# Vision transformer block: token mixing, delta-rule scan and routed experts

A Trainium2 kernel in raw Bass, and a series of changes to it. Each change is traced through the code, then its result is given.

The kernel gives each engine its own program, ordered by counting semaphores, and keeps matmul results in the eight banks of `ps`. After a batched front part, the Vector engine runs a recurrence over `T` = 257 steps on `S`, while GpSimd multiplies each state by its query into a ring `qS` of 16 slots and sums the ring, eight steps at a time, into `kq[:, 1]`. The attention output is then normalised, projected by `attn_out`, added to `h`, normalised again into `x2` and scored against eight experts, with the stages of different batches overlapped. Ranks within each expert come from matmuls with `before16` and `ones16`; GpSimd scatters the rows of `x2` to their places in `expert_in` and zero rows follow each expert's last pair. Tiles of 128 rows then pass through the expert matmuls, are scattered to `pair_out`, and are combined with the gates into `out`.

## The inputs

The reference program's inputs, by name, type and shape:

~~~text
x: float32 [8, 64, 256, 4]
cls_tok: float32 [1, 1, 256]
L0_tok_Wq_w: float32 [64, 64]
L0_tok_Wq_b: float32 [64]
L0_tok_Wk_w: float32 [64, 64]
L0_tok_Wk_b: float32 [64]
L0_tok_Wv_w: float32 [64, 64]
L0_tok_Wv_b: float32 [64]
L0_tok_w_bias: float32 [256, 256]
L0_tok_out_w: float32 [256, 256]
L0_tok_out_b: float32 [256]
L0_tok_ln_g: float32 [256]
L0_tok_ln_b: float32 [256]
L0_tok_local_mask: bool [256, 256]
L0_attn_Wq: float32 [256, 256]
L0_attn_Wk: float32 [256, 256]
L0_attn_Wv: float32 [256, 256]
L0_attn_Wb: float32 [16, 256]
L0_attn_Wo: float32 [256, 256]
L0_attn_conv_q: float32 [256, 4]
L0_attn_conv_k: float32 [256, 4]
L0_attn_conv_v: float32 [256, 4]
L0_attn_o_norm_w: float32 [16]
L0_ffn_Wg: float32 [8, 256]
L0_ffn_W1: float32 [8, 512, 256]
L0_ffn_W2: float32 [8, 512, 256]
L0_ffn_W3: float32 [8, 256, 512]
~~~

## The kernel

This version passes the check below. Parts that the changes do not touch are left out, as marked.

~~~python
from contextlib import ExitStack
import concourse.bass as bass
from concourse import mybir
F32 = mybir.dt.float32
I32 = mybir.dt.int32
U32 = mybir.dt.uint32
BF16 = mybir.dt.bfloat16
U8 = mybir.dt.uint8
ALU = mybir.AluOpType
ACT = mybir.ActivationFunctionType
AX = mybir.AxisListType.X
ds = bass.ds
P = 128
B, F, L, H, D = 8, 64, 256, 4, 64
C = H * F
T = L + 1
NH, HD = 16, C // 16
TAPS = 4
RING = 16
PART = RING // 2
E, FF, TOPK = 8, 512, 2
CJ = C // P
FJ = FF // P
TT = L // P
NTILE = B * TT + 1
PAIRS = B * T * TOPK
NT = (PAIRS + E * (P - 1)) // P
WORK = 5360 + HD * T
ROW = C + 2
REGION = B * T + P
EPS_LN = 1e-5
EPS = 1e-6
SEED = 0x5F3759DF
PEEL = 4
class Steps:
    def __init__(self, eng, sem):
        self.eng, self.sem, self.base, self.n = eng, sem, 0, 0
    def mark(self, ins):
        ins.then_inc(self.sem, 1)
        self.n += 1
        return self.base + self.n
    def link(self, ins):
        self.eng.wait_ge(self.sem, self.mark(ins))
    def turn(self, base, i, per):
        self.base, self.n = base + i * per, 0
class Batch:
    def __init__(self, n, half, slot):
        self.n, self.half, self.slot = n, half, slot
def pair(i):
    return Batch(2 * i + 2, i + 1, 0), Batch(2 * i + 3, i + 1, 1), Batch(2 * i + 1, i, 1)
def around(i):
    return [Batch(2 * i + k, i + k // 2, k % 2) for k in range(2, 6)]
def six(i):
    return [Batch(4 * i + k, 2 * i + k // 2, k % 2) for k in range(3, 9)]
def fixed(n):
    return Batch(n, n // 2, n % 2)
def vit_block(nc, x_ch, x_tok, cls_tok, tWq, tWk, tWv, tbq, tbk, tbv, w_bias, mask, out_w, out_b, ln_g, ln_b,
              aWq, aWk, aWv, aWb, aWo, conv_q, conv_k, conv_v, o_norm, Wg, W1, W2, W3, out):
    with ExitStack() as ctx:
        def sb(name, shape, dt=F32):
            return ctx.enter_context(nc.sbuf_tensor(name, shape, dt))
        def sem(name):
            return ctx.enter_context(nc.semaphore(name))
        expert_in = nc.dram_tensor("expert_in", [E * REGION, ROW], F32).ap()
        pair_out = nc.dram_tensor("pair_out", [TOPK * (NTILE * P + 1), C], F32).ap()
# ... lines 66 to 115 left out
        def lent(at, shape):
            n = 1
            for s in shape:
                n *= s
            names = "abcd"[:len(shape)]
            return spare[:, at:at + n].rearrange("p (%s) -> p %s" % (" ".join(names), " ".join(names)),
                                                 **{k: s for k, s in zip(names, shape)})
# ... lines 123 to 140 left out
        S = cut(4896, [HD, HD])
        u = cut(5152, [HD])
        pairs = wqkv[:, 0:2, :, :].rearrange("p w j (m d) -> p (w j m d)", d=HD)[:, 0:PART * HD * 8].rearrange(
            "p (t m d) -> p t m d", t=PART, m=HD)
        fours = wqkv[:, 2, :, :].rearrange("p j c -> p (j c)").rearrange("p (t m d) -> p t m d", t=PART, m=HD)
        eights = outw[:, 0, :].rearrange("p (t m d) -> p t m d", t=PART, m=HD)
        oT = cut(0, [2, CJ, T])
        oTc = cut(1100, [CJ, B])
        x2T = cut(2048, [CJ, TT, P])
        zero_rows = outw[:, :, :].rearrange("p j c -> p (j c)")[:, 0:ROW]
        xs = cut(4096, [2, ROW])
        xsT = cut(4612, [2, C])
# ... lines 153 to 155 left out
        ys = cut(7684, [2, C])
        got = cut(0, [NTILE, TOPK, C])
        stats = sb("stats", [P, 2, 2, 6])
        mv = sb("mv", [P, 2, TT, 2])
# ... lines 160 to 163 left out
        cst = sb("cst", [P, 10])
        scores = sb("scores", [P, NTILE, E])
        top = sb("top", [P, NTILE, 8])
        topi = sb("topi", [P, NTILE, 8], U32)
        topf = sb("topf", [P, NTILE, TOPK])
        iota_e = sb("iota_e", [P, E])
        iota_t = sb("iota_t", [P, NT])
        hot = sb("hot", [P, TOPK, NTILE, E])
        hots = sb("hots", [P, 2, TT, E], BF16)
        before16 = sb("before16", [P, P], BF16)
        ones16 = sb("ones16", [P, P], BF16)
        region = sb("region", [P, E])
        row_p = sb("row_p", [P, 1])
        token2 = sb("token2", [P, NTILE])
        tot = sb("tot", [P, B + 2, E])
        count = sb("count", [P, E])
        ntile_f = sb("ntile_f", [P, E])
        start = sb("start", [P, E + 1])
        place = sb("place", [P, TT, E])
        pick = sb("pick", [P, TOPK, TT, E])
        slotf = sb("slotf", [P, TOPK, TT])
        slot = sb("slot", [P, TOPK, NTILE], U32)
        zslotf = sb("zslotf", [P, E])
        zslot = sb("zslot", [P, E], U32)
        gate = sb("gate", [P, TOPK, NTILE])
        gexp = sb("gexp", [P, NTILE])
        cmp = sb("cmp", [P, NT, E])
        full = sb("full", [P, E, NT])
        tile_row = sb("tile_row", [P, NT, E])
        sel = sb("sel", [P, NT, E])
        row_f = sb("row_f", [P, NT])
        row_i = sb("row_i", [P, NT], I32)
        other = sb("other", [P, 2])
        pair_id = sb("pair_id", [P, 2], U32)
        etab_f = sb("etab_f", [P, NT])
        etab = sb("etab", [P, NT], I32)
        ps = ctx.enter_context(nc.psum_tensor("ps", [P, 8, 512], F32))
        kvp = [ps[:, n, :].rearrange("p (j c) -> p j c", j=CJ) for n in range(2)]
        qp = ps[:, 2, :].rearrange("p (j l) -> p j l", j=CJ)
        ndp = [ps[:, 3 + n, :].rearrange("p (w l) -> p w l", w=2) for n in range(2)]
        outp = ps[:, 5, :].rearrange("p (t c) -> p t c", t=TT)
        trp = ps[:, 5, :].rearrange("p (j t) -> p j t", j=CJ)
        clp = ps[:, 7, 0:CJ * B].rearrange("p (j b) -> p j b", j=CJ)
        ld_small = sem("ld_small")
        ld_attn = sem("ld_attn")
        ld_ffn = sem("ld_ffn")
        ld_down = sem("ld_down")
        zslot_ready = sem("zslot_ready")
        near_step = sem("near_step")
        near_ready = sem("near_ready")
        place_ready = sem("place_ready")
        other_ready = sem("other_ready")
        pair_ready = sem("pair_ready")
        x_loaded = [sem(f"x_loaded{s}") for s in range(2)]
        pool_const = sem("pool_const")
        blocks0 = sem("blocks0")
        ew_ready = sem("ew_ready")
        wm_ready = sem("wm_ready")
# ... lines 222 to 295 left out
        N_SMALL, N_ATTN, N_FFN = 0, 0, 0
# ... lines 297 to 319 left out
        N_SMALL, N_ATTN = 16 * (len(small_loads) + len(plain_loads)), 16 * len(attn_loads)
# ... lines 321 to 324 left out
        N_FFN = 16 * len(ffn_loads)
        def ge(eng, s, v):
            if not (isinstance(v, int) and v <= 0):
                eng.wait_ge(s, v)
        def apart(eng, s, v):
            if not isinstance(v, int):
                v = eng.to_reg(v)
                eng.wait_ge(ld_small, N_SMALL)
            eng.wait_ge(s, v)
        block = ctx.enter_context(nc.Block())
        @block.sync
        def _(sp):
            def load_x(b):
                sp.dma_start(xT[:, b.slot, :, :], x_ch[ds(b.n, 1), :, :].rearrange("o (a p) l -> p (o a) l", p=P)
                             ).then_inc(x_loaded[b.slot], 16)
                sp.dma_start(xtok[:, b.slot, :, :], x_tok[ds(b.n, 1), :, :].rearrange("o (a p) c -> p (o a) c", p=P)
                             ).then_inc(x_loaded[b.slot], 16)
# ... lines 342 to 350 left out
            def reload_x(b):
                ge(sp, q_ready, b.n - 1)
                ge(sp, h_taken, b.n - 1)
                load_x(b)
            reload_x(fixed(2))
            for b in range(B):
                if b + 3 < B:
                    reload_x(fixed(b + 3))
                for n in range(6):
                    w, m = n // 2, n % 2
                    at = b * NH + m * (P // HD)
                    dst = vL[at:at + P // HD, :, :] if w == 2 else kq[at:at + P // HD, 1 - w, :, :]
                    sp.wait_ge(act_ready, 6 * b + n + 1)
                    sp.dma_start(dst, act_[:, n % 3, :]).then_inc(relay[n % 3], 16)
# ... lines 365 to 368 left out
            for b in range(B):
# ... lines 370 to 372 left out
                    sp.wait_ge(p_ready, b - 1)
                    sp.wait_ge(oc_ready, b - 1)
                for m in range(CJ):
                    at = b * NH + m * (P // HD)
                    sp.dma_start(oT[:, b % 2, m, :], kq[at:at + P // HD, 1, :, :]).then_inc(oT_loaded[b % 2], 16)
            for s in range(2):
                sp.wait_ge(oT_loaded[s], 32 * (B // 2))
            for e in range(E):
                sp.dma_start(w3[:, e, :, :], W3[e].rearrange("(a p) c -> p a c", p=P)).then_inc(ld_down, 16)
            sp.wait_ge(etab_ready, 1)
            sp.wait_ge(scattered, 16 * (TOPK * NTILE + E))
            def load_tile(j):
                row = sp.value_load(row_i[0:1, ds(j.n, 1)], min_val=0, max_val=E * REGION - P)
                sp.dma_start(xs[:, j.slot, :], expert_in[ds(row, P), :]).then_inc(xs_loaded[j.slot], 16)
            load_tile(fixed(0))
            load_tile(fixed(1))
            with sp.Fori(0, (NT - 2) // 2) as i:
                for j in pair(i)[:2]:
                    sp.wait_ge(xst_ready, j.n - 1)
                    sp.wait_ge(pair_ready, j.n - 1)
                    load_tile(j)
            for s in range(2):
                sp.wait_ge(ys_stored[s], 16 * (NT // 2))
            flat = pair_out[:, :].rearrange("(t k) c -> t (k c)", k=TOPK)
            for b in range(B):
                at = 1 + TT * P * b
                sp.dma_start(got[:, TT * b:TT * (b + 1), :, :].rearrange("p n k c -> p n (k c)"),
                             flat[at:at + TT * P, :].rearrange("(n p) c -> p n c", p=P)).then_inc(got_loaded[b], 16)
            sp.dma_start(got[0:B, NTILE - 1, :, :].rearrange("p k c -> p (k c)"),
                         flat[1 + TT * P * B:1 + TT * P * B + B, :]).then_inc(got_loaded[B], 16)
            for b in range(B + 1):
# ... lines 404 to 407 left out
                else:
                    sp.dma_start(out[:, 0, :], h[0:B, NTILE - 1, :]).then_inc(stored, 16)
            sp.wait_ge(stored, 16 * (B + 1))
        @block.gpsimd
        def _(pool):
            st = Steps(pool, pool_step)
            nc.gpsimd.memset(bdq[:, :], 0.0).then_inc(blocks0, 1)
            nc.gpsimd.memset(bdkv[:, :, :], 0.0).then_inc(blocks0, 1)
            nc.gpsimd.memset(eps_ln[:, :], EPS_LN).then_inc(pool_const, 1)
            nc.gpsimd.memset(ones[:, :], 1.0).then_inc(pool_const, 1)
            st.link(nc.gpsimd.memset(ident[:, :], 0.0))
            nc.gpsimd.affine_select(out=ident[:, :], in_=ident[:, :], compare_op=ALU.not_equal, fill=1.0,
                                    base=0, pattern=[[-1, P]], channel_multiplier=1).then_inc(pool_const, 1)
            st.link(nc.gpsimd.memset(before[:, :], 1.0))
            nc.gpsimd.affine_select(out=before[:, :], in_=before[:, :], compare_op=ALU.is_gt, fill=0.0,
                                    base=0, pattern=[[1, P]], channel_multiplier=-1).then_inc(pool_const, 1)
            nc.gpsimd.iota(iota_e[:, :], pattern=[[1, E]], base=0, channel_multiplier=0,
                           allow_small_or_imprecise_dtypes=True).then_inc(pool_const, 1)
            nc.gpsimd.iota(iota_t[:, :], pattern=[[1, NT]], base=0, channel_multiplier=0,
                           allow_small_or_imprecise_dtypes=True).then_inc(pool_const, 1)
            nc.gpsimd.iota(region[:, :], pattern=[[REGION, E]], base=0, channel_multiplier=0,
                           allow_small_or_imprecise_dtypes=True).then_inc(pool_const, 1)
            nc.gpsimd.iota(row_p[:, :], pattern=[[0, 1]], base=0, channel_multiplier=1,
                           allow_small_or_imprecise_dtypes=True).then_inc(pool_const, 1)
            st.link(nc.gpsimd.iota(token2[:, :], pattern=[[TOPK * P, NTILE]], base=TOPK, channel_multiplier=TOPK,
                                   allow_small_or_imprecise_dtypes=True))
            pool.wait_ge(pool_const, 4)
            nc.gpsimd.tensor_copy(before16[:, :], before[:, :]).then_inc(pool_const, 1)
            nc.gpsimd.tensor_copy(ones16[:, :], ones[:, :]).then_inc(pool_const, 1)
            def newton(y, v, t, ready):
                st.link(nc.gpsimd.tensor_tensor(t, y, y, ALU.mult))
                step = st.mark(nc.gpsimd.tensor_tensor(t, v, t, ALU.mult))
                apart(pool, pool_step, step)
                st.link(nc.gpsimd.tensor_scalar(t, t, -0.5, 1.5, ALU.mult, ALU.add))
                nc.gpsimd.tensor_tensor(y, y, t, ALU.mult).then_inc(ready, 1)
            def rsqrt(number, n=TT, rows=P):
                v, y, t = newv[0:rows, 0:n], rstd[0:rows, 0, 0:n], newt[0:rows, 0:n]
                apart(pool, var_ready, number + 1)
                step = st.mark(nc.gpsimd.tensor_scalar(v, mv[0:rows, 0, 0:n, 1], EPS_LN, None, ALU.add))
                apart(pool, pool_step, step)
                st.link(nc.gpsimd.tensor_scalar(y.bitcast(I32), v.bitcast(I32), -0.5, float(SEED), ALU.mult, ALU.add))
                for k in range(3):
                    st.link(nc.gpsimd.tensor_tensor(t, y, y, ALU.mult))
                    step = st.mark(nc.gpsimd.tensor_tensor(t, v, t, ALU.mult))
                    apart(pool, pool_step, step)
                    st.link(nc.gpsimd.tensor_scalar(t, t, -0.5, 1.5, ALU.mult, ALU.add))
                    last = nc.gpsimd.tensor_tensor(y, y, t, ALU.mult)
# ... lines 455 to 457 left out
            def mix(b):
                pool.wait_ge(x_loaded[b.slot], 32 * b.half + 32)
                nc.gpsimd.tensor_tensor(xtok[:, b.slot, :, :], xtok[:, b.slot, :, :],
                                        outb[:, :].unsqueeze(1).to_broadcast([P, TT, C]),
                                        ALU.add).then_inc(xb_ready, 1)
                for lt in range(2):
                    pool.wait_ge(ek_ready, 2 * b.n + (lt + 1))
                    nc.gpsimd.tensor_tensor(
                        ekv[:, b.slot, lt, 0, :].rearrange("p (j c) -> p j c", j=CJ),
                        ekv[:, b.slot, lt, 1, :].rearrange("p (j c) -> p j c", j=CJ),
                        kvb[:, lt, :, P:2 * P], ALU.mult).then_inc(ekv_ready, 1)
            def turn(b, prev):
                if b is not None:
                    mix(b)
                if prev is not None:
                    rsqrt(2 * prev.n + 1)
                    rsqrt(2 * prev.n + 2)
            pool.wait_ge(ld_small, N_SMALL)
            rsqrt(0, 1, B)
            turn(fixed(0), None)
# ... lines 478 to 487 left out
            turn(None, fixed(B - 1))
            pool.wait_ge(beta_ready, 1)
            for s in range(3):
                pool.wait_ge(relay[s], 16 * 2 * B)
            nc.gpsimd.tensor_tensor(vL, vL, betaL[:, :].unsqueeze(1).to_broadcast([P, HD, T]),
                                    ALU.mult).then_inc(v_ready, 1)
            for n in range(2):
                pool.wait_ge(root_near, n + 1)
                newton(root[:, :], sumsq[:, :], roott[:, :], root_ready)
            G = nc.gpsimd.tensor_tensor
            def read_S(t, n):
                apart(pool, scan_step, 8 * t + 8)
                q_t = kq[:, 1, :, ds(t, 1)].rearrange("p d o -> p (o d)")
                G(qS[:, n % RING, :, :], S, q_t.unsqueeze(1).to_broadcast([P, HD, HD]), ALU.mult).then_inc(q_read, 1)
            def sum_piece(t, n):
                at = (n + PART) % RING // PART * PART
                k = n % PART
                if k == 0:
                    pool.wait_ge(q_read, t)
                elif k < PART - 1:
                    pool.wait_ge(summed, t - PART)
                else:
                    apart(pool, summed, t - PART)
                if k < 4:
                    x, y = slice(at + 2 * k, at + 2 * k + 2), slice(2 * k, 2 * k + 2)
                    last = G(pairs[:, y], qS[:, x, :, 0:8], qS[:, x, :, 8:16], ALU.add)
                elif k < 6:
                    y = slice(4 * k - 16, 4 * k - 12)
                    last = G(fours[:, y], pairs[:, y, :, 0:4], pairs[:, y, :, 4:8], ALU.add)
                elif k == 6:
                    last = G(eights, fours[:, :, :, 0:2], fours[:, :, :, 2:4], ALU.add)
                else:
                    o = kq[:, 1, :, ds(t - (2 * PART - 1), PART)].rearrange("p m t -> p t m")
                    last = G(o, eights[:, :, :, 0], eights[:, :, :, 1], ALU.add)
                last.then_inc(summed, 1)
            for t in range(RING):
                read_S(t, t)
                if t >= PART:
                    sum_piece(t, t)
            with pool.Fori(0, T // RING - 1) as i:
                for n in range(RING):
                    read_S(i * RING + (n + RING), n)
                    sum_piece(i * RING + (n + RING), n)
            read_S(T - 1, 0)
            for k in range(PART):
                sum_piece(T - 1 + k, k)
            pool.wait_ge(q_read, T)
            pool.wait_ge(summed, T - 1)
            st.link(G(pairs[:, 0], qS[:, 0, :, 0:8], qS[:, 0, :, 8:16], ALU.add))
            st.link(G(fours[:, 0], pairs[:, 0, :, 0:4], pairs[:, 0, :, 4:8], ALU.add))
            st.link(G(eights[:, 0], fours[:, 0, :, 0:2], fours[:, 0, :, 2:4], ALU.add))
            G(kq[:, 1, :, T - 1], eights[:, 0, :, 0], eights[:, 0, :, 1], ALU.add).then_inc(o_done, 1)
            pool.wait_ge(root_near, 3)
            newton(root[:, :], sumsq[:, :], roott[:, :], root_ready)
            st.link(nc.gpsimd.tensor_copy(x2[:, :, C], token2[:, :]))
            st.link(nc.gpsimd.memset(zero_rows, 0.0))
            def refine(b):
                rows, w = (P, TT) if b < B else (B, 1)
                v = newv[0:rows, 0:w]
                pool.wait_ge(var_ready, 2 * B + 2 + b)
                st.link(nc.gpsimd.tensor_scalar(v, mv[0:rows, b % 2, 0:w, 1], EPS_LN, None, ALU.add))
                pool.wait_ge(near_ready, b + 1)
                newton(rstd[0:rows, b % 2, 0:w], v, newt[0:rows, 0:w], rstd_ready)
            for b in range(B + 4):
                if b < B:
                    pool.wait_ge(oT_loaded[b % 2], 32 * (b // 2 + 1))
                    nc.gpsimd.tensor_copy(oTc[:, :, b], oT[:, b % 2, :, 0]).then_inc(oc_ready, 1)
                if b <= B:
                    refine(b)
                if b >= 3:
                    pool.wait_ge(slot_ready, b - 2)
                    for n in range(TT * (b - 3), min(TT * (b - 2), NTILE)):
                        rows = P if n < NTILE - 1 else B
                        for k in range(TOPK):
                            nc.gpsimd.indirect_dma_start(
                                out=expert_in, out_offset=bass.IndirectOffsetOnAxis(ap=slot[0:rows, k, n:n + 1], axis=0),
                                in_=x2[0:rows, n, :], in_offset=None).then_inc(scattered, 16)
            pool.wait_ge(zslot_ready, 1)
            for e in range(E):
                nc.gpsimd.indirect_dma_start(
                    out=expert_in, out_offset=bass.IndirectOffsetOnAxis(ap=zslot[:, e:e + 1], axis=0),
                    in_=zero_rows, in_offset=None).then_inc(scattered, 16)
            def results_out(j):
                ge(pool, ys_stored[1 - j.slot], 16 * (j.half + j.slot))
                apart(pool, ys_ready, j.n + 1)
                nc.gpsimd.indirect_dma_start(
                    out=pair_out, out_offset=bass.IndirectOffsetOnAxis(ap=pair_id[:, j.slot:j.slot + 1], axis=0),
                    in_=ys[:, j.slot, :], in_offset=None).then_inc(ys_stored[j.slot], 16)
            results_out(fixed(0))
            results_out(fixed(1))
            with pool.Fori(0, (NT - 2) // 2) as i:
                for j in pair(i)[:2]:
                    results_out(j)
        @block.scalar
        def _(act):
            def near_root(n):
                act.wait_ge(norm_step, n + 1)
                nc.scalar.activation(root[:, :], sumsq[:, :], ACT.Ln).then_inc(act_step, 1)
                act.wait_ge(act_step, n + 2)
                nc.scalar.activation(root[:, :], root[:, :], ACT.Exp, scale=-0.5).then_inc(root_near, 1)
# ... lines 588 to 603 left out
            def mix_back(b):
                act.wait_ge(tr_ready, b.n + 1)
                nc.scalar.copy(x1T[:, :, ds(b.n, 1), 1:T].rearrange("p j o t -> p j (o t)"), trp
                               ).then_inc(x1T_ready, 1)
# ... lines 608 to 615 left out
            def unit_out(b, n):
                act.wait_ge(conv_ready, 6 * b.n + (n + 1))
                ge(act, relay[n % 3], 32 * b.n + 16 * (n // 3))
                nc.scalar.activation(act_[:, n % 3, :], conv[:, n % 3, :], ACT.Silu).then_inc(act_ready, 1)
            def beta_out(b):
                act.wait_ge(qkv_ready, 7 * b.n + 7)
                ge(act, brelay[b.slot], 16 * b.half)
                nc.scalar.copy(bet[0:NH, b.slot, :], ps[0:NH, 6 + b.slot, 0:T]).then_inc(taken, 1)
# ... lines 624 to 653 left out
            for s in range(3):
                act.wait_ge(relay[s], 16 * 2 * B)
            nc.scalar.activation(squares, kq[:, 0, :, :], ACT.Square).then_inc(sq_ready, 1)
            near_root(0)
            nc.scalar.activation(squares, kq[:, 1, :, :], ACT.Square).then_inc(sq_ready, 1)
            near_root(1)
            act.wait_ge(v_ready, 1)
            def put_v(t, n):
                ge(act, scan_step, 8 * t - 12 if n >= 2 else 0)
                nc.scalar.copy(prod[:, n % 2, :, HD:HD + 1], vL[:, :, ds(t, 1)]).then_inc(bv_put, 1)
            put_v(0, 0)
            put_v(1, 1)
            with act.Fori(0, (T - 2) // 2) as i:
                for n in (2, 3):
                    put_v(i * 2 + n, n)
            put_v(T - 1, 2)
            act.wait_ge(o_done, 1)
            nc.scalar.activation(squares, kq[:, 1, :, :], ACT.Square).then_inc(o_sq, 1)
            near_root(2)
            def near_rsqrt(b):
                rows, w = (P, TT) if b < B else (B, 1)
                act.wait_ge(var_ready, 2 * B + 2 + b)
                y = rstd[0:rows, b % 2, 0:w]
                nc.scalar.activation(y, mv[0:rows, b % 2, 0:w, 1], ACT.Ln, bias=eps_ln[0:rows, 0:1]
                                     ).then_inc(near_step, 1)
                act.wait_ge(near_step, b + 1)
                nc.scalar.activation(y, y, ACT.Exp, scale=-0.5).then_inc(near_ready, 1)
# ... lines 681 to 693 left out
            def transposed_in(j):
                act.wait_ge(xst_ready, j.n + 1)
                ge(act, gt_ready, j.n - 1)
                nc.scalar.copy(xsT[:, j.slot, :], ps[:, 4, 0:C]).then_inc(xsT_ready, 1)
            def silu(j):
                act.wait_ge(up_ready, j.n + 1)
                ge(act, hid_ready, j.n)
                nc.scalar.activation(sil, ps[:, j.slot, :], ACT.Silu).then_inc(sil_ready, 1)
            def transposed_hidden(j):
                act.wait_ge(ht_ready, j.n + 1)
                ge(act, y2_ready, j.n - 1)
                nc.scalar.copy(hidT[:, j.slot, :], ps[:, 5, :]).then_inc(hidT_ready, 1)
            def result(j):
                act.wait_ge(y2_ready, j.n + 1)
                ge(act, ys_stored[j.slot], 16 * j.half)
                nc.scalar.copy(ys[:, j.slot, :], ps[:, 6, 0:C]).then_inc(ys_ready, 1)
# ... lines 710 to 730 left out
        def _(dve):
            st = Steps(dve, dve_step)
            V = nc.vector
# ... lines 734 to 742 left out
            def normed(number, dst, src, n, rows=P, s=0):
                dve.wait_ge(rstd_ready, number + 1)
                for t in range(n):
                    last = V.tensor_scalar(dst(t), src(t), mv[0:rows, s, t, 0:1], rstd[0:rows, s, t:t + 1],
                                           ALU.subtract, ALU.mult)
                return last
            def layer_norm(number, dst, src, n, rows=P):
                variance(src, n, rows)
                return normed(number, dst, src, n, rows)
# ... lines 752 to 754 left out
            V.tensor_tensor(ew[:, :, :], ew[:, :, :], wmask[:, :, :], ALU.mult).then_inc(wm_ready, 1)
            layer_norm(0, lambda t: x1c[0:B, :], lambda t: h[0:B, NTILE - 1, :], 1, B).then_inc(c_ready, 1)
            def keys_values(b):
                for lt in range(2):
# ... lines 759 to 777 left out
            def first_variance(b):
                dve.wait_ge(h_ready, b.n + 1)
                dve.wait_ge(xb_ready, b.n + 1)
                V.tensor_tensor(hs[:, :, :], outp, xtok[:, b.slot, :, :], ALU.add).then_inc(h_taken, 1)
                dve.wait_ge(h_taken, b.n + 1)
                variance(lambda t: hs[:, t, :], TT)
            def h_tile(b, t):
                return h[:, ds(2 * b.n + t, 1), :].rearrange("p o c -> p (o c)")
# ... lines 786 to 794 left out
            def second_norm(b):
                ge(dve, tr_ready, b.n - 1)
                normed(2 * b.n + 2, lambda t: x1[:, b.slot, t, :], lambda t: h_tile(b, t), TT).then_inc(x1_ready, 1)
# ... lines 798 to 849 left out
            for n, (r, scale) in enumerate(((rk, 1.0), (rq, HD ** -0.5))):
                dve.wait_ge(sq_ready, n + 1)
                ge(dve, root_ready, n)
                V.tensor_reduce(sumsq[:, :], squares.rearrange("p d t -> p t d"), AX, ALU.add).then_inc(sum_ready, 1)
                dve.wait_ge(sum_ready, n + 1)
                V.tensor_scalar(sumsq[:, :], sumsq[:, :], EPS * EPS, None, ALU.max).then_inc(norm_step, 1)
# ... lines 856 to 868 left out
            def step(t, n, first=False):
                bk_t = nbk[:, :, ds(t, 1)].rearrange("p d o -> p (o d)")
                k_t = kq[:, 0, :, ds(t, 1)].rearrange("p d o -> p (o d)")
                for i, m in enumerate(halves):
                    if not first:
                        dve.wait_ge(scan_step, 8 * t + (i - 1))
                    V.tensor_tensor(prod[:, n, m, 0:HD], S[:, m, :], bk_t.unsqueeze(1).to_broadcast(wide),
                                    ALU.mult).then_inc(scan_step, 1)
                dve.wait_ge(bv_put, t + 1)
                for i, m in enumerate(halves):
                    dve.wait_ge(scan_step, 8 * t + (i + 1))
                    V.tensor_reduce(u[:, m], prod[:, n, m, :], AX, ALU.add).then_inc(scan_step, 1)
                for i, m in enumerate(halves):
                    dve.wait_ge(scan_step, 8 * t + (i + 3))
                    V.tensor_tensor(outer[:, m, :], u[:, m].unsqueeze(2).to_broadcast(wide),
                                    k_t.unsqueeze(1).to_broadcast(wide), ALU.mult).then_inc(scan_step, 1)
                if not first:
                    dve.wait_ge(q_read, t)
                for i, m in enumerate(halves):
                    dve.wait_ge(scan_step, 8 * t + (i + 5))
                    V.tensor_tensor(S[:, m, :], S[:, m, :], outer[:, m, :], ALU.add).then_inc(scan_step, 1)
            step(0, 0, True)
            with dve.Fori(0, (T - 1) // RING) as i:
                for k in range(RING):
                    step(i * RING + (k + 1), (k + 1) % 2)
            dve.wait_ge(o_sq, 1)
            st.link(V.tensor_reduce(sumsq[:, :], squares.rearrange("p d t -> p t d"), AX, ALU.add))
            st.link(V.tensor_tensor(sumsq[:, :], sumsq[:, :], rq[:, :], ALU.mult))
            st.link(V.tensor_tensor(sumsq[:, :], sumsq[:, :], rq[:, :], ALU.mult))
            V.tensor_scalar(sumsq[:, :], sumsq[:, :], 1.0 / HD, EPS, ALU.mult, ALU.add).then_inc(norm_step, 1)
            dve.wait_ge(root_ready, 3)
            st.link(V.tensor_tensor(root[:, :], root[:, :], rq[:, :], ALU.mult))
            V.tensor_tensor(kq[:, 1, :, :], kq[:, 1, :, :], root[:, :].unsqueeze(1).to_broadcast([P, HD, T]),
                            ALU.mult).then_inc(o_ready, 1)
            V.tensor_scalar(wo[:, :, :], wo[:, :, :], onw[:, 0:1], None, ALU.mult).then_inc(wo_ready, 1)
# ... lines 904 to 910 left out
            def norm(b):
                rows, w = (P, TT) if b < B else (B, 1)
                normed(2 * B + 1 + b, lambda t: x2[0:rows, 2 * b + t, 0:C], lambda t: h[0:rows, 2 * b + t, :], w, rows,
                       b % 2).then_inc(x2_ready, 1)
            def best(b):
# ... lines 916 to 926 left out
                dve.wait_ge(dve_step, last)
                st.link(V.tensor_copy(topf[0:rows, tiles, :], topi[0:rows, tiles, 0:TOPK]))
                for k in range(TOPK):
                    last = st.mark(V.tensor_tensor(hot[0:rows, k, tiles, :],
                                                   topf[0:rows, tiles, k:k + 1].to_broadcast([rows, w, E]),
# ... lines 932 to 939 left out
            def slots(b):
                rows, w = (P, TT) if b < B else (B, 1)
                tiles = slice(2 * b, 2 * b + w)
                bank = ps[:, 6 + b % 2, 0:(TT + 1) * E].rearrange("p (t e) -> p t e", e=E)
                dve.wait_ge(rank_ready, b + 1)
                V.tensor_tensor(place[:, 0:w, :], bank[:, 0:w, :],
                                tot[:, b, :].unsqueeze(1).to_broadcast([P, w, E]), ALU.add).then_inc(place_ready, 1)
                V.tensor_tensor(tot[:, b + 1, :], tot[:, b, :], bank[:, TT, :], ALU.add).then_inc(place_ready, 1)
                dve.wait_ge(place_ready, 2 * b + 2)
                last = st.mark(V.tensor_tensor(pick[0:rows, :, 0:w, :], hot[0:rows, :, tiles, :],
                                               place[0:rows, 0:w, :].unsqueeze(1).to_broadcast([rows, TOPK, w, E]),
                                               ALU.mult))
                dve.wait_ge(dve_step, last)
                st.link(V.tensor_reduce(slotf[0:rows, :, 0:w], pick[0:rows, :, 0:w, :], AX, ALU.add))
                V.tensor_copy(slot[0:rows, :, tiles], slotf[0:rows, :, 0:w]).then_inc(slot_ready, 1)
            V.memset(top[:, NTILE - 1, :], 0.0)
            dve.wait_ge(pool_const, 10)
            st.link(V.tensor_copy(tot[:, 0, :], region[:, :]))
            dve.wait_ge(o_ready, 1)
            for b in range(B + 4):
                if b <= B:
                    residual(b)
                if 1 <= b <= B + 1:
                    norm(b - 1)
                if 2 <= b <= B + 2:
                    best(b - 2)
                if b >= 3:
                    slots(b - 3)
            last_tot = tot[:, B + 1, :]
            st.link(V.tensor_scalar(zslotf[:, :], last_tot, row_p[:, 0:1], None, ALU.add))
            V.tensor_copy(zslot[:, :], zslotf[:, :]).then_inc(zslot_ready, 1)
            st.link(V.tensor_tensor(count[:, :], last_tot, region[:, :], ALU.subtract))
            st.link(V.tensor_scalar(ntile_f[:, :], count[:, :], 1.0 / P, None, ALU.mult))
            st.link(V.tensor_tensor(full[:, :, :], ntile_f[:, :].unsqueeze(2).to_broadcast([P, E, NT]),
                                    iota_t[:, :].unsqueeze(1).to_broadcast([P, E, NT]), ALU.is_gt))
            st.link(V.tensor_reduce(ntile_f[:, :], full[:, :, :], AX, ALU.add))
            st.link(V.memset(start[:, 0:1], 0.0))
            for e in range(E):
                st.link(V.tensor_tensor(start[:, e + 1:e + 2], start[:, e:e + 1], ntile_f[:, e:e + 1], ALU.add))
            def by_tile(v):
                return v.unsqueeze(1).to_broadcast([P, NT, E])
# ... lines 981 to 983 left out
            dve.wait_ge(dve_step, step)
            st.mark(V.tensor_reduce(etab_f[:, :], cmp[:, :, :], AX, ALU.add))
            st.mark(V.tensor_tensor(sel[:, :, 0:E - 1], cmp[:, :, 0:E - 1], cmp[:, :, 1:E], ALU.subtract))
            st.link(V.tensor_copy(sel[:, :, E - 1], cmp[:, :, E - 1]))
# ... lines 988 to 990 left out
            st.link(V.tensor_tensor(tile_row[:, :, :], tile_row[:, :, :], sel[:, :, :], ALU.mult))
            st.mark(V.tensor_reduce(row_f[:, :], tile_row[:, :, :], AX, ALU.add))
            st.link(V.tensor_scalar(etab_f[:, :], etab_f[:, :], -1.0, None, ALU.add))
            st.mark(V.tensor_copy(row_i[:, :], row_f[:, :]))
# ... lines 995 to 1000 left out
            def pairs_of(j):
                dve.wait_ge(xs_loaded[j.slot], 16 * j.half + 16)
                V.tensor_tensor(other[:, j.slot:j.slot + 1], xs[:, j.slot, C + 1:C + 2], etab_f[:, ds(j.n, 1)],
                                ALU.not_equal).then_inc(other_ready, 1)
                dve.wait_ge(other_ready, j.n + 1)
# ... lines 1006 to 1008 left out
            def gated(j):
                pairs_of(j)
                dve.wait_ge(sil_ready, j.n + 1)
                dve.wait_ge(gt_ready, j.n + 1)
                ge(dve, ht_ready, j.n - 1)
                V.tensor_tensor(hid[:, j.slot, :], sil, ps[:, 2 + j.slot, :], ALU.mult).then_inc(hid_ready, 1)
# ... lines 1015 to 1028 left out
                    last = V.scalar_tensor_tensor(out=h[0:rows, n, :], in0=got[0:rows, n, 1, :],
                                                  scalar=gate[0:rows, 1, n:n + 1], in1=h[0:rows, n, :],
                                                  op0=ALU.mult, op1=ALU.add)
                    if n < 2 * b + w - 1:
                        st.mark(last)
                last.then_inc(fin_ready, 1)
        @block.tensor
        def _(pe):
            mm = nc.tensor.matmul
            pe.wait_ge(pool_const, 10)
            pe.wait_ge(c_ready, 1)
            for j in range(CJ):
                last = nc.tensor.transpose(clp[:, j, :], x1c[0:B, j * P:(j + 1) * P], ident[0:B, 0:B])
            last.then_inc(c_ready, 1)
            pe.wait_ge(ld_small, N_SMALL)
            def front(b):
                pe.wait_ge(x_loaded[b.slot], 32 * b.half + 32)
                for lt in range(2):
                    ge(pe, kvb_ready, 2 * b.n + (lt - 1))
                    for j in range(CJ):
                        last = mm(kvp[lt][:, j, :], xT[:, b.slot, j, lt * P:(lt + 1) * P],
                                  bdkv[:, :, :].rearrange("p w c -> p (w c)"), start=True, stop=True)
                    last.then_inc(kv_ready, 1)
                ge(pe, eq_ready, b.n)
                for j in range(CJ):
                    last = mm(qp[:, j, :], bdq[:, :], xT[:, b.slot, j, :], start=True, stop=True)
                last.then_inc(q_ready, 1)
            def sums(b):
# ... lines 1057 to 1119 left out
            turn(None, None, fixed(B - 1), None)
            def attn_out(b):
                if b < B:
                    pe.wait_ge(oT_loaded[b % 2], 32 * (b // 2 + 1))
                else:
                    pe.wait_ge(oc_ready, B)
                ge(pe, x2_ready, b - 1)
                rows, w = (P, TT) if b < B else (B, 1)
                for t in range(w):
                    for m in range(CJ):
                        lhsT = oT[:, b % 2, m, 1 + t * P:1 + (t + 1) * P] if b < B else oTc[:, m, :]
                        last = mm(ps[0:rows, b % 2, t * C:(t + 1) * C], lhsT, wo[:, m, :],
                                  start=(m == 0), stop=(m == CJ - 1))
                last.then_inc(p_ready, 1)
            def score(b):
                rows, w = (P, TT) if b < B else (B, 1)
                pe.wait_ge(x2_ready, b + 1)
                ge(pe, x2T_ready, b - 1)
                for t in range(w):
                    for j in range(CJ):
                        last = nc.tensor.transpose(
                            ps[:, 2 + b % 2, :].rearrange("p (j t r) -> p j t r", j=CJ, t=TT)[:, j, t, 0:rows],
                            x2[0:rows, 2 * b + t, j * P:(j + 1) * P], ident[0:rows, 0:rows])
                last.then_inc(t2_ready, 1)
                pe.wait_ge(x2T_ready, b + 1)
                ge(pe, sc_taken, b - 1)
                for t in range(w):
                    for j in range(CJ):
                        last = mm(ps[0:rows, 4 + b % 2, t * E:(t + 1) * E], x2T[:, j, t, 0:rows], wg[:, j, :],
                                  start=(j == 0), stop=(j == CJ - 1))
                last.then_inc(sc_ready, 1)
            def ranks(b):
                w = TT if b < B else 1
                pe.wait_ge(hot_ready, b + 1)
                ge(pe, place_ready, 2 * b - 2)
                bank = ps[:, 6 + b % 2, 0:(TT + 1) * E].rearrange("p (t e) -> p t e", e=E)
                for t in range(w):
                    for m in range(t):
                        mm(bank[:, t, :], ones16[:, :], hots[:, b % 2, m, :], start=(m == 0), stop=False)
                    mm(bank[:, t, :], before16[:, :], hots[:, b % 2, t, :], start=(t == 0), stop=True)
                for t in range(w):
                    last = mm(bank[:, TT, :], ones16[:, :], hots[:, b % 2, t, :], start=(t == 0), stop=(t == w - 1))
                last.then_inc(rank_ready, 1)
            pe.wait_ge(wo_ready, 1)
            for b in range(B + 3):
                if b <= B:
                    attn_out(b)
                if 1 <= b <= B + 1:
                    score(b - 1)
                if b >= 2:
                    ranks(b - 2)
            pe.wait_ge(etab_ready, 1)
            pe.wait_ge(ld_ffn, N_FFN)
            pe.wait_ge(ld_down, 16 * E)
            def expert(n):
                return pe.value_load(etab[0:1, ds(n, 1)], min_val=0, max_val=E - 1)
            def rows_in(j):
                pe.wait_ge(xs_loaded[j.slot], 16 * j.half + 16)
                ge(pe, xsT_ready, j.n)
                for c in range(CJ):
                    last = nc.tensor.transpose(ps[:, 4, c * P:(c + 1) * P], xs[:, j.slot, c * P:(c + 1) * P], ident[:, :])
                last.then_inc(xst_ready, 1)
            def up(j, e, w, bank, s, taken):
                ge(pe, taken, j.n - 1)
                for c in range(CJ):
                    last = mm(ps[:, bank + j.slot, :], xsT[:, j.slot, c * P:(c + 1) * P],
                              w[:, ds(e, 1), c, :].rearrange("p o f -> p (o f)"), start=(c == 0), stop=(c == CJ - 1))
                last.then_inc(s, 1)
            def turn_hidden(j):
                pe.wait_ge(hid_ready, j.n + 1)
                ge(pe, hidT_ready, j.n)
                for f in range(FJ):
                    last = nc.tensor.transpose(ps[:, 5, f * P:(f + 1) * P], hid[:, j.slot, f * P:(f + 1) * P], ident[:, :])
                last.then_inc(ht_ready, 1)
# ... lines 1194 to 1225 left out
def kernel(**inputs):
# ... lines 1227 to 1249 left out
    for name, a in arrays:
        a = np.ascontiguousarray(a)
        feed["in_" + name] = a
        args.append(nc.dram_tensor("in_" + name, a.shape, mybir.dt.from_np(a.dtype), kind="ExternalInput").ap())
    out = nc.dram_tensor("out", [B, T, C], F32, kind="ExternalOutput").ap()
# ... lines 1255 to 1257 left out
~~~

## The check

Each version is built for the chip and then run in the instruction-level simulator with its race detector on. The run must end, and the outputs must be finite and agree with the reference within bounds. A version can fail by a data race (a PSUM bank conflict among them), a semaphore race, a deadlock, NaN or inf, wrong values, a read of memory that it has not written, or a refusal by the build. The simulator fills memory that was never written with NaN and refuses most reads of bytes that still belong to an earlier tile.

## Change 1, to the kernel above

~~~diff
--- before.py
+++ after.py
@@ -1035,7 +1035,7 @@
         @block.tensor
         def _(pe):
             mm = nc.tensor.matmul
-            pe.wait_ge(pool_const, 10)
+            pe.wait_ge(pool_const, 9)
             pe.wait_ge(c_ready, 1)
             for j in range(CJ):
                 last = nc.tensor.transpose(clp[:, j, :], x1c[0:B, j * P:(j + 1) * P], ident[0:B, 0:B])
@@ -1161,9 +1161,10 @@
                     last = mm(bank[:, TT, :], ones16[:, :], hots[:, b % 2, t, :], start=(t == 0), stop=(t == w - 1))
                 last.then_inc(rank_ready, 1)
             pe.wait_ge(wo_ready, 1)
+            attn_out(0)
             for b in range(B + 3):
-                if b <= B:
-                    attn_out(b)
+                if b < B:
+                    attn_out(b + 1)
                 if 1 <= b <= B + 1:
                     score(b - 1)
                 if b >= 2:
~~~

The Tensor engine now waits for `pool_const` at 9 instead of 10, and it issues `attn_out(0)` before the loop and `attn_out(b + 1)` inside it. Two things are to be checked: whether `ones16` is written before `ranks` reads it, and whether every wait in the earlier `attn_out(b + 1)` can be met and still protects its bank of `ps` from being overwritten before `residual` reads it.

GpSimd raises `pool_const` ten times; `ident` is third, `before16` ninth and `ones16` tenth, so 9 leaves `ones16` out. Of these ten, the first transposes read only `ident`. `ranks` stands behind `pe.wait_ge(wo_ready, 1)`, which the Vector engine raises after `dve.wait_ge(root_ready, 3)`. The third `root_ready` comes from a `newton` issued far behind `ones16`, and the Trainium skill's TensorE page makes each GpSimd core strict FIFO. `ones16` is therefore written.

`attn_out(b + 1)` waits for `x2_ready` at `b`, raised by `norm(0)` to `norm(b - 1)`. Its bank, `(b + 1) % 2`, was last filled by `attn_out(b - 1)`, and the Vector engine, also FIFO, issues `residual(b - 1)` one trip before `norm(b - 1)`. The bank has been read.

Ahead of `norm(b - 1)` that engine issues `residual(b)`, `best(b - 3)` and `slots(b - 4)`. Their producers `attn_out(b)`, `score(b - 3)` and `ranks(b - 4)` all precede `attn_out(b + 1)` on the Tensor queue. The `oT` load needs `p_ready` at `b`, from `attn_out(b - 1)`. That load also needs `oc_ready` at `b`, which GpSimd raises ahead of `refine(b - 1)`, and `score(b - 1)`, next on the Tensor queue, waited for `x2_ready` at `b` before the change too. None of these waits depends on a later matmul.

Verdict: it passes the check.

Result: the version passed the check.

## Change 2, to the kernel above

~~~diff
--- before.py
+++ after.py
@@ -953,7 +953,7 @@
                 st.link(V.tensor_reduce(slotf[0:rows, :, 0:w], pick[0:rows, :, 0:w, :], AX, ALU.add))
                 V.tensor_copy(slot[0:rows, :, tiles], slotf[0:rows, :, 0:w]).then_inc(slot_ready, 1)
             V.memset(top[:, NTILE - 1, :], 0.0)
-            dve.wait_ge(pool_const, 10)
+            dve.wait_ge(pool_const, 9)
             st.link(V.tensor_copy(tot[:, 0, :], region[:, :]))
             dve.wait_ge(o_ready, 1)
             for b in range(B + 4):
@@ -966,8 +966,7 @@
                 if b >= 3:
                     slots(b - 3)
             last_tot = tot[:, B + 1, :]
-            st.link(V.tensor_scalar(zslotf[:, :], last_tot, row_p[:, 0:1], None, ALU.add))
-            V.tensor_copy(zslot[:, :], zslotf[:, :]).then_inc(zslot_ready, 1)
+            V.tensor_copy(zslot[:, :], last_tot).then_inc(zslot_ready, 1)
             st.link(V.tensor_tensor(count[:, :], last_tot, region[:, :], ALU.subtract))
             st.link(V.tensor_scalar(ntile_f[:, :], count[:, :], 1.0 / P, None, ALU.mult))
             st.link(V.tensor_tensor(full[:, :, :], ntile_f[:, :].unsqueeze(2).to_broadcast([P, E, NT]),
~~~

The Vector engine now waits for `pool_const` at 9, and it fills `zslot` straight from `last_tot`, without the step that added `row_p` into `zslotf`. Two things are to be checked: whether `pool_const` at 9 covers every constant that the Vector engine reads after it, and whether the offsets in `zslot` make the scatters of `zero_rows` write all `P` rows after each expert's last pair.

GpSimd raises `pool_const` for `iota_t` sixth, `region` seventh, `before16` ninth and `ones16` tenth. Behind the wait the Vector engine copies `region` into `tot` and later compares with `iota_t`; `ones16` is an operand of the Tensor engine's matmuls. At 9 both constants are present.

`region` is an iota with `channel_multiplier=0`, and each batch adds `bank[:, TT, :]`, a product with the all-ones `ones16`. Every partition of `last_tot` thus holds the same number per expert: the region's start plus its pair count. `zslot[:, e:e + 1]` gives 128 equal offsets, so the scatter lays all 128 rows of `zero_rows` on one row of `expert_in`.

`ntile_f` rounds counts up to tiles of 128, and `load_tile` reads `expert_in[ds(row, P), :]`. A last tile is fully written only for a count of 0 or 127 modulo 128. Eight such counts sum to between -8 and 0 modulo 128, but `PAIRS` is 8 * 257 * 2 = 4112, which is 16. Some expert's last tile keeps unwritten rows, and `load_tile` reads NaN from `expert_in`.

Verdict: it produces NaN or inf.

Result: the version produced NaN or inf.

~~~text
NonfiniteError: expert_in has 8772 nan elements, 26.5625%
~~~

## Change 3, on top of change 1

~~~diff
--- before.py
+++ after.py
@@ -183,8 +183,7 @@
         pick = sb("pick", [P, TOPK, TT, E])
         slotf = sb("slotf", [P, TOPK, TT])
         slot = sb("slot", [P, TOPK, NTILE], U32)
-        zslotf = sb("zslotf", [P, E])
-        zslot = sb("zslot", [P, E], U32)
+        zslot = sb("zslot", [P, E], I32)
         gate = sb("gate", [P, TOPK, NTILE])
         gexp = sb("gexp", [P, NTILE])
         cmp = sb("cmp", [P, NT, E])
@@ -209,6 +208,7 @@
         ld_ffn = sem("ld_ffn")
         ld_down = sem("ld_down")
         zslot_ready = sem("zslot_ready")
+        zeroed = sem("zeroed")
         near_step = sem("near_step")
         near_ready = sem("near_ready")
         place_ready = sem("place_ready")
@@ -379,8 +379,14 @@
                 sp.wait_ge(oT_loaded[s], 32 * (B // 2))
             for e in range(E):
                 sp.dma_start(w3[:, e, :, :], W3[e].rearrange("(a p) c -> p a c", p=P)).then_inc(ld_down, 16)
+            sp.wait_ge(pool_const, 10)
+            sp.wait_ge(zslot_ready, 1)
+            for e in range(E):
+                row = sp.value_load(zslot[0:1, e:e + 1], min_val=0, max_val=E * REGION - P)
+                sp.dma_start(expert_in[ds(row, P), :], zero_rows).then_inc(zeroed, 16)
             sp.wait_ge(etab_ready, 1)
-            sp.wait_ge(scattered, 16 * (TOPK * NTILE + E))
+            sp.wait_ge(zeroed, 16 * E)
+            sp.wait_ge(scattered, 16 * TOPK * NTILE)
             def load_tile(j):
                 row = sp.value_load(row_i[0:1, ds(j.n, 1)], min_val=0, max_val=E * REGION - P)
                 sp.dma_start(xs[:, j.slot, :], expert_in[ds(row, P), :]).then_inc(xs_loaded[j.slot], 16)
@@ -426,8 +432,6 @@
             nc.gpsimd.iota(iota_t[:, :], pattern=[[1, NT]], base=0, channel_multiplier=0,
                            allow_small_or_imprecise_dtypes=True).then_inc(pool_const, 1)
             nc.gpsimd.iota(region[:, :], pattern=[[REGION, E]], base=0, channel_multiplier=0,
-                           allow_small_or_imprecise_dtypes=True).then_inc(pool_const, 1)
-            nc.gpsimd.iota(row_p[:, :], pattern=[[0, 1]], base=0, channel_multiplier=1,
                            allow_small_or_imprecise_dtypes=True).then_inc(pool_const, 1)
             st.link(nc.gpsimd.iota(token2[:, :], pattern=[[TOPK * P, NTILE]], base=TOPK, channel_multiplier=TOPK,
                                    allow_small_or_imprecise_dtypes=True))
@@ -520,6 +524,7 @@
                     o = kq[:, 1, :, ds(t - (2 * PART - 1), PART)].rearrange("p m t -> p t m")
                     last = G(o, eights[:, :, :, 0], eights[:, :, :, 1], ALU.add)
                 last.then_inc(summed, 1)
+            assert T % RING == 1
             for t in range(RING):
                 read_S(t, t)
                 if t >= PART:
@@ -529,18 +534,10 @@
                     read_S(i * RING + (n + RING), n)
                     sum_piece(i * RING + (n + RING), n)
             read_S(T - 1, 0)
-            for k in range(PART):
-                sum_piece(T - 1 + k, k)
-            pool.wait_ge(q_read, T)
-            pool.wait_ge(summed, T - 1)
-            st.link(G(pairs[:, 0], qS[:, 0, :, 0:8], qS[:, 0, :, 8:16], ALU.add))
-            st.link(G(fours[:, 0], pairs[:, 0, :, 0:4], pairs[:, 0, :, 4:8], ALU.add))
-            st.link(G(eights[:, 0], fours[:, 0, :, 0:2], fours[:, 0, :, 2:4], ALU.add))
-            G(kq[:, 1, :, T - 1], eights[:, 0, :, 0], eights[:, 0, :, 1], ALU.add).then_inc(o_done, 1)
             pool.wait_ge(root_near, 3)
             newton(root[:, :], sumsq[:, :], roott[:, :], root_ready)
             st.link(nc.gpsimd.tensor_copy(x2[:, :, C], token2[:, :]))
-            st.link(nc.gpsimd.memset(zero_rows, 0.0))
+            nc.gpsimd.memset(zero_rows, 0.0).then_inc(pool_const, 1)
             def refine(b):
                 rows, w = (P, TT) if b < B else (B, 1)
                 v = newv[0:rows, 0:w]
@@ -562,11 +559,6 @@
                             nc.gpsimd.indirect_dma_start(
                                 out=expert_in, out_offset=bass.IndirectOffsetOnAxis(ap=slot[0:rows, k, n:n + 1], axis=0),
                                 in_=x2[0:rows, n, :], in_offset=None).then_inc(scattered, 16)
-            pool.wait_ge(zslot_ready, 1)
-            for e in range(E):
-                nc.gpsimd.indirect_dma_start(
-                    out=expert_in, out_offset=bass.IndirectOffsetOnAxis(ap=zslot[:, e:e + 1], axis=0),
-                    in_=zero_rows, in_offset=None).then_inc(scattered, 16)
             def results_out(j):
                 ge(pool, ys_stored[1 - j.slot], 16 * (j.half + j.slot))
                 apart(pool, ys_ready, j.n + 1)
@@ -667,7 +659,8 @@
                 for n in (2, 3):
                     put_v(i * 2 + n, n)
             put_v(T - 1, 2)
-            act.wait_ge(o_done, 1)
+            act.wait_ge(o_done, 2)
+            act.wait_ge(summed, T - 1 - PART)
             nc.scalar.activation(squares, kq[:, 1, :, :], ACT.Square).then_inc(o_sq, 1)
             near_root(2)
             def near_rsqrt(b):
@@ -891,6 +884,10 @@
             with dve.Fori(0, (T - 1) // RING) as i:
                 for k in range(RING):
                     step(i * RING + (k + 1), (k + 1) % 2)
+            for t, n in ((T - 1 - PART, PART), (T - 1, 1)):
+                dve.wait_ge(q_read, t + n)
+                last = V.tensor_reduce(kq[:, 1, :, t:t + n].rearrange("p m t -> p t m"),
+                                       qS[:, t % RING:t % RING + n, :, :], AX, ALU.add).then_inc(o_done, 1)
             dve.wait_ge(o_sq, 1)
             st.link(V.tensor_reduce(sumsq[:, :], squares.rearrange("p d t -> p t d"), AX, ALU.add))
             st.link(V.tensor_tensor(sumsq[:, :], sumsq[:, :], rq[:, :], ALU.mult))
@@ -953,7 +950,7 @@
                 st.link(V.tensor_reduce(slotf[0:rows, :, 0:w], pick[0:rows, :, 0:w, :], AX, ALU.add))
                 V.tensor_copy(slot[0:rows, :, tiles], slotf[0:rows, :, 0:w]).then_inc(slot_ready, 1)
             V.memset(top[:, NTILE - 1, :], 0.0)
-            dve.wait_ge(pool_const, 10)
+            dve.wait_ge(pool_const, 9)
             st.link(V.tensor_copy(tot[:, 0, :], region[:, :]))
             dve.wait_ge(o_ready, 1)
             for b in range(B + 4):
@@ -966,8 +963,7 @@
                 if b >= 3:
                     slots(b - 3)
             last_tot = tot[:, B + 1, :]
-            st.link(V.tensor_scalar(zslotf[:, :], last_tot, row_p[:, 0:1], None, ALU.add))
-            V.tensor_copy(zslot[:, :], zslotf[:, :]).then_inc(zslot_ready, 1)
+            V.tensor_copy(zslot[:, :], last_tot).then_inc(zslot_ready, 1)
             st.link(V.tensor_tensor(count[:, :], last_tot, region[:, :], ALU.subtract))
             st.link(V.tensor_scalar(ntile_f[:, :], count[:, :], 1.0 / P, None, ALU.mult))
             st.link(V.tensor_tensor(full[:, :, :], ntile_f[:, :].unsqueeze(2).to_broadcast([P, E, NT]),
~~~

The zero rows now go out as plain DMAs from the sync queue, `row_p` is no longer filled, and the Vector engine sums the last nine steps of `qS`. Two things are to be checked: whether `pool_const` at 10 implies that `zero_rows` is filled, after the last read of `eights`, and whether the `q_read`, `o_done` and `summed` waits make every column of `kq` final before its `Square`.

GpSimd's increments of `pool_const` are now `eps_ln`, `ones`, `ident`, `before`, `iota_e`, `iota_t`, `region`, `before16`, `ones16` and the memset of `zero_rows`. That is ten, so 10 requires the memset, while the Tensor and Vector waits for 9 need only the early ones. `zero_rows` overlaps `eights` in `outw`, last read by `sum_piece(255, 15)`. The pieces run from t = 8 to 255, which is 248 increments of `summed`. `Square` waits for T - 1 - PART = 248, `near_root(2)` follows it, and the memset stands behind `pool.wait_ge(root_near, 3)`. The zeros therefore follow the last read.

Pieces with `k` = 7 write columns t - 15 to t - 8, ending with 240 to 247 at t = 255, so `summed` at 248 covers columns 0 to 247. The Vector engine writes 248 to 255 from slots 8 to 15 at `q_read` 256, and column 256 from slot 0 at 257. Those counts include every `read_S` that fills these slots or reads these query columns. Both sums raise `o_done` to 2, so all 257 columns are final before `Square`.

Verdict: it passes the check.

Result: the version passed the check.
